# A change to a kernel

A Trainium2 kernel in raw Bass. Each change is traced through the code before it is run; then its result is given, and at the end why.

## The inputs

From the reference program:

~~~python
kernel_name = 'mk_recurrent_d2_jaxref_r4_d6d27f'
~~~

The reference program's inputs, by name, type and shape:

~~~text
L0_attn_x: float32 [4, 1024, 256]
L0_attn_proj_mat: float32 [16, 128]
L0_attn_wq: float32 [256, 256]
L0_attn_bq: float32 [256]
L0_attn_wk: float32 [256, 256]
L0_attn_bk: float32 [256]
L0_attn_wv: float32 [256, 256]
L0_attn_bv: float32 [256]
L0_attn_wo: float32 [256, 256]
L0_attn_bo: float32 [256]
L0_attn_ln1_g: float32 [256]
L0_attn_ln1_b: float32 [256]
L0_attn_w1: float32 [256, 1024]
L0_attn_b1: float32 [1024]
L0_attn_w2: float32 [1024, 256]
L0_attn_b2: float32 [256]
L0_attn_ln2_g: float32 [256]
L0_attn_ln2_b: float32 [256]
L0_ffn_W_r: float32 [256, 256]
L0_ffn_W_k: float32 [256, 256]
L0_ffn_W_v: float32 [256, 256]
L0_ffn_mu_r: float32 [256]
L0_ffn_mu_k: float32 [256]
L1_attn_W_in: float32 [1024, 256]
L1_attn_conv_w: float32 [512, 4]
L1_attn_conv_b: float32 [512]
L1_attn_W_xproj: float32 [48, 512]
L1_attn_W_dt: float32 [512, 16]
L1_attn_b_dt: float32 [512]
L1_attn_A_log: float32 [512, 16]
L1_attn_D_skip: float32 [512]
L1_attn_W_out: float32 [256, 512]
L1_ffn_gate_W: float32 [256, 8]
L1_ffn_gate_b: float32 [8]
L1_ffn_W1: float32 [8, 256, 512]
L1_ffn_b1: float32 [8, 512]
L1_ffn_W2: float32 [8, 512, 256]
L1_ffn_b2: float32 [8, 256]
L1_ffn_ln_gamma: float32 [256]
L1_ffn_ln_beta: float32 [256]
~~~

## The kernel

This version passes the check below. Parts that the changes do not touch are left out, as marked.

~~~python
import numpy as np
from contextlib import ExitStack
import concourse.bass as bass
from concourse import mybir
F32 = mybir.dt.float32
BF16 = mybir.dt.bfloat16
I32 = mybir.dt.int32
ALU = mybir.AluOpType
ACT = mybir.ActivationFunctionType
AX = mybir.AxisListType
B, L, D = 4, 1024, 256
P = 128
TB = L // P
NT = B * TB
KD = D // P
CH = 512
NC_ = L // CH
EPS = 1e-5
H, DH, M = 16, 16, 128
# ... lines 20 to 24 left out
E, HE = 8, 512
class Ring:
    def __init__(self, names, n):
        self.n = n
        self.of = {}
        self.uses = [0] * n
        for i, name in enumerate(names):
            s = i % n
            self.of[name] = (s, self.uses[s])
            self.uses[s] += 1
JOBS_A = (
# ... lines 36 to 43 left out
def phase_a(nc, g):
    ring = Ring(JOBS_A, 3)
    ctx = ExitStack()
    with ctx:
        def sb(name, shape, dt=F32):
            return ctx.enter_context(nc.sbuf_tensor(name, shape, dt))
        def sem(name):
            return ctx.enter_context(nc.semaphore(name))
# ... lines 52 to 60 left out
        ident = sb("ident_a", [P, P])
# ... lines 62 to 94 left out
        W = [ctx.enter_context(nc.psum_tensor(f"work{i}", [P, 2 * CH], F32)) for i in range(3)]
        kvp = ctx.enter_context(nc.psum_tensor("kvp", [P, CH], F32))
        atp = ctx.enter_context(nc.psum_tensor("atp", [P, CH], F32))
        sums = (kvp, atp)
        w_in = sem("w_in"); bias_in = sem("bias_in"); bias_split = sem("bias_split")
        zeroed = sem("zeroed"); prep = sem("prep")
        xin_in = sem("xin_in"); xres_in = sem("xres_in"); stored = sem("stored")
        full = [sem(f"full{i}") for i in range(3)]
# ... lines 103 to 108 left out
        h_ok = sem("h_ok"); mix_ok = sem("mix_ok"); th_ok = sem("th_ok")
        kr_ok = sem("kr_ok"); kact_ok = sem("kact_ok"); out_ok = sem("out_ok"); g_ok = sem("g_ok")
        x1_ok = sem("x1_ok"); xnT_ok = sem("xnT_ok"); lg_ok = sem("lg_ok")
        READ = {}
# ... lines 113 to 133 left out
        def slot(*job):
            return W[ring.of[job][0]]
        def wait_full(e, b, *job):
            s, use = ring.of[job]
            e.wait_ge(full[s], b * ring.uses[s] + use + 1)
        def wait_slot(e, b, *job):
            at = JOBS_A.index(job)
            if at >= 3:
                s, per, k = READ[JOBS_A[at - 3]]
                e.wait_ge(s, b * per + k)
        with nc.Block() as block:
            @block.sync
            def _(sp):
                def load(dst, src):
                    sp.dma_start(dst, src).then_inc(w_in, 16)
# ... lines 149 to 167 left out
                def batch(b, last):
                    sp.dma_start(xres[:, :, :], tokens(g["x"][b])).then_inc(xres_in, 16)
                    if not last:
                        sp.wait_ge(tr_ok, b * 6 + 4)
                        sp.dma_start(xin[:, :, :], tokens(g["x"][b + 1])).then_inc(xin_in, 16)
                    sp.wait_ge(x1_ok, b + 1)
                    sp.dma_start(tokens(g["x1_s"][b]), s1[:, :, :]).then_inc(stored, 16)
                    sp.wait_ge(xh_ok, b * 2 * TB + 2 * TB)
                    sp.dma_start(tokens(g["xn1_s"][b]), xh[:, :, :]).then_inc(stored, 16)
                    sp.wait_ge(xnT_ok, b * NC_ + NC_)
                    sp.dma_start(g["xn1T_s"][b], kr[:, :, :]).then_inc(stored, 16)
# ... lines 179 to 252 left out
                    def link(k):
                        n[0] += k
                        dv.wait_ge(dve, b * DVE_LINKS + n[0])
# ... lines 256 to 389 left out
            def _(pe):
# ... lines 391 to 394 left out
                def done(ins, *job):
                    ins.then_inc(full[ring.of[job][0]], 1)
# ... lines 397 to 419 left out
                with pe.Fori(0, B) as b:
# ... lines 421 to 433 left out
                    def key_turns(s):
# ... lines 435 to 438 left out
                        for tt in range(2):
                            for i in range(2):
                                r = 32 * (2 * j + i)
                                t = 2 * tp + tt
                                ins = mm(slot("kf", s)[:, i * CH + tt * 2 * M:i * CH + (tt + 1) * 2 * M],
# ... lines 444 to 446 left out
                    def query_turns(s):
                        mt, c, j, e = s // 8, s // 4 % 2, s // 2 % 2, s % 2
                        wait_slot(pe, b, "qf", s)
                        for i in range(2):
                            r = 32 * (2 * j + i)
                            ins = mm(slot("qf", s)[:, i * CH:(i + 1) * CH], proj[r:r + 32, e, :], qT[r:r + 32, mt, c * CH:(c + 1) * CH],
                                     start=True, stop=True)
                        done(ins, "qf", s)
                    def key_sums(s):
# ... lines 456 to 462 left out
                        for tt in range(2):
                            for i in range(2):
                                for cs, f in enumerate((fs, fc)):
                                    pair = mt * 4 + 2 * j + i
                                    r = 32 * (2 * i + cs)
                                    ins = mm(sums[g_ % 2][r:r + 32, 0:2 * M], v[:, 2 * tp + tt, pair * 2 * DH:(pair + 1) * 2 * DH],
# ... lines 469 to 471 left out
                    def turn_sums(g_):
                        pe.wait_ge(kvs_ok, b * 4 + g_ + 1)
                        for e in range(2):
                            ins = nc.tensor.transpose(sums[g_ % 2][:, (2 + e) * M:(3 + e) * M], kvs[:, e * M:(e + 1) * M], ident[:, :])
                        ins.then_inc(kv_turned, 1)
                    def attend(s):
# ... lines 478 to 484 left out
                        for cs, f in enumerate((fs, fc)):
                            for i in range(2):
                                a = 2 * j + i
                                ins = mm(atp[32 * a:32 * a + 32, :], kv[:, mt * 4 + a, e, cs, :], f[:, s % 2, i * CH:(i + 1) * CH],
# ... lines 489 to 511 left out
                    for c in range(NC_):
                        pe.wait_ge(tr_ok, b * 6 + 5 + c)
                        for q in range(MF // 2):
                            wait_slot(pe, b, "h", c, q)
                            for j in range(2):
                                m = 2 * q + j
                                for k in range(KD):
                                    ins = mm(slot("h", c, q)[:, j * CH:(j + 1) * CH], w1[:, k, m * P:(m + 1) * P],
                                             x2T[:, k, c * CH:(c + 1) * CH], start=(k == 0), stop=(k == KD - 1))
                            done(ins, "h", c, q)
                        pe.wait_ge(h_ok, b * MF + (c + 1) * MF // 2)
# ... lines 523 to 526 left out
                    for c in range(NC_):
                        pe.wait_ge(xh_ok, b * 2 * TB + TB + 4 * c + 4)
                        transposes(b, "xn", c, xh)
                    wait_slot(pe, b, "gate")
                    pe.wait_ge(xnT_ok, b * 2 + 2)
                    for t in range(TB):
                        out = slot("gate")[:, t * E:(t + 1) * E]
                        for k in range(KD):
                            mm(out, kr[:, k, t * P:(t + 1) * P], gate_w[:, k, :], start=(k == 0), stop=False)
                        ins = mm(out, ones3[:, :], bias3[:, 3 * D:3 * D + E], start=False, stop=True)
                    done(ins, "gate")
# ... lines 538 to 547 stand in the diff
        def sem(name):
# ... lines 549 to 744 stand in the diff
                    v_.tensor_tensor(bcr[:, :], bcr[:, :], bc2[:, :], ALU.subtract).then_inc(bc_split, 1)
# ... lines 746 to 883 stand in the diff
N1, N2 = E * HE // P, E * D // P
def phase_e(nc, g):
    with ExitStack() as ctx:
        def sb(name, shape, dt=F32):
            return ctx.enter_context(nc.sbuf_tensor(name, shape, dt))
        def sem(name):
            return ctx.enter_context(nc.semaphore(name))
        def ps(name, shape):
            return ctx.enter_context(nc.psum_tensor(name, shape, F32))
# ... lines 893 to 901 left out
        ident = sb("ident_e", [P, P])
# ... lines 903 to 906 left out
        def table(t, e, by_tile=True):
            at = taken[0]
            taken[0] += t * e
            return part[:, :, :].rearrange("p t d -> p (t d)")[:, at:at + t * e].rearrange("p (a b) -> p a b", b=e if by_tile else t)
# ... lines 911 to 933 left out
        w_ok = sem("e_w_ok"); c_ok = sem("e_const"); bs = sem("e_bias_split"); b_in = sem("e_bias_in")
        rt = sem("e_route"); rt_pe = sem("e_route_pe"); rt_act = sem("e_route_act"); rt_ok = sem("e_route_ok")
        zeroed = sem("e_zeroed"); tok_in = [sem(f"e_tok_in{q}") for q in range(NT // GROUP)]; sc = sem("e_scattered")
        got_in = [sem(f"e_got_in{q}") for q in range(NT // GROUP)]; part_ok = sem("e_part_ok"); boosted = sem("e_boosted")
        xs_in = [sem(f"e_xs_in{i}") for i in range(GROUP)]; t1 = sem("e_t1"); t1c = sem("e_t1c"); m1 = sem("e_m1"); m1c = sem("e_m1c")
        t2 = sem("e_t2"); t2c = sem("e_t2c"); m2 = sem("e_m2"); m2c = sem("e_m2c"); ys_out = [sem(f"e_ys_out{i}") for i in range(GROUP)]
        m_in = [sem(f"e_m_in{i}") for i in range(2)]; x1_in = sem("e_x1_in"); f_dve = sem("e_norm_chain"); f_n = sem("e_normed")
# ... lines 941 to 943 left out
        LOADS = 5 + 2 * E
# ... lines 945 to 967 left out
        with nc.Block() as block:
            @block.sync
            def _(sp):
                def load(dst, src):
                    sp.dma_start(dst, src).then_inc(w_ok, 16)
# ... lines 973 to 1085 left out
            def _(dv):
# ... lines 1087 to 1156 left out
                def link(ins, n=1):
                    ins.then_inc(f_dve, 1)
                    c[0] += 1
                    if n:
                        dv.wait_ge(f_dve, c[0])
# ... lines 1162 to 1180 left out
                def gated(q):
# ... lines 1182 to 1187 left out
                    v_.tensor_tensor(got[:, group(q), :], got[:, group(q), :], tok[:, group(q), :], ALU.add).then_inc(f_ok, 1)
                for q in range(NQ):
# ... lines 1190 to 1193 left out
                    v_.tensor_tensor(got[:, group(q), :], got[:, group(q), :], gb(1), ALU.add).then_inc(f_n, 1)
# ... lines 1195 to 1198 left out
            def _(pe):
                mm = nc.tensor.matmul
                pe.wait_ge(c_ok, 9)
                for r in range(2):
                    pe.wait_ge(rt, one_hot_at[r])
                    flat = oh[:, :, :].rearrange("p t e -> p (t e)")
                    mm(X0[:, 0:NT * E], tri[:, :], flat, start=True, stop=True).then_inc(rt_pe, 1)
                    mm(X1[:, 0:NT * E], ones[:, :], flat, start=True, stop=True).then_inc(rt_pe, 1)
                pe.wait_ge(rt_ok, 1)
                pe.wait_ge(b_in, 96)
                pe.wait_ge(w_ok, 16 * LOADS)
                def turned_in(r, q, i):
# ... lines 1211 to 1213 left out
                    for k in range(KD):
                        ins = nc.tensor.transpose(pT1[:, i % 2, k * P:(k + 1) * P], xs[:, i, k * P:(k + 1) * P], ident[:, :])
                    ins.then_inc(t1, 1)
                def hidden(r, q, i):
                    n = (r * NG + q) * GROUP + i
                    e = pe.value_load(texp[0:1, r, bass.ds(q * GROUP + i, 1)], min_val=0, max_val=E - 1)
                    pe.wait_ge(t1c, n + 3)
                    pe.wait_ge(m1c, n + 1)
                    for k in range(KD):
                        mm(pM1[:, i % 2, :], xsT[:, i % 2, k * P:(k + 1) * P], e_w1[:, k, bass.ds(e * HE, HE)], start=(k == 0), stop=False)
                    mm(pM1[:, i % 2, :], ones3[:, :], bias3[:, bass.ds(e * HE, HE)], start=False, stop=True).then_inc(m1, 1)
                def hidden_turned(r, q, i):
# ... lines 1226 to 1228 left out
                    for k in range(HE // P):
                        ins = nc.tensor.transpose(pT2[:, i % 2, k * P:(k + 1) * P], hs[:, i % 2, k * P:(k + 1) * P], ident[:, :])
                    ins.then_inc(t2, 1)
                def rows_out(r, q, i):
                    n = (r * NG + q) * GROUP + i
                    e = pe.value_load(texp[0:1, r, bass.ds(q * GROUP + i, 1)], min_val=0, max_val=E - 1)
                    pe.wait_ge(t2c, n + 3)
                    pe.wait_ge(m2c, n + 1)
                    for k in range(HE // P):
                        mm(pM2[:, i % 2, 0:D], hT[:, i % 2, k * P:(k + 1) * P], e_w2[:, k, bass.ds(e * D, D)], start=(k == 0), stop=False)
                    mm(pM2[:, i % 2, 0:D], ones3[:, :], bias3[:, bass.ds(e * D + E * HE, D)], start=False, stop=True).then_inc(m2, 1)
# ... lines 1240 to 1246 stand in the diff
        g["lg"] = lg
        phase_a(nc, g)
        phase_m(nc, g)
        phase_e(nc, g)
INPUTS = (
    [(n, "L0_attn_" + n, False) for n in ("bq", "bk", "ln1_g", "ln1_b", "ln2_g", "ln2_b", "b1", "bv", "bo", "b2",
                                          "wq", "wk", "wv", "wo", "w1", "w2", "x")]
    + [("proj", "L0_attn_proj_mat", False), ("mu_r", "L0_ffn_mu_r", False), ("mu_k", "L0_ffn_mu_k", False)]
    + [(f"W_{n}T", "L0_ffn_W_" + n, True) for n in "rkv"]
    + [(n + "T", "L1_attn_" + n, True) for n in ("W_in", "W_xproj", "W_dt", "W_out")]
    + [(n, "L1_attn_" + n, False) for n in ("A_log", "conv_w", "conv_b", "b_dt", "D_skip")]
# ... lines 1258 to 1260 left out
def kernel(**inputs):
# ... lines 1262 to 1269 left out
    for name, a in arrays.items():
        g[name[3:]] = nc.dram_tensor(name, a.shape, F32, kind="ExternalInput").ap()
    g["out"] = nc.dram_tensor("out", [B, L, D], F32, kind="ExternalOutput").ap()
# ... lines 1273 to 1275 left out
~~~

## The check

Each version is built for the chip and then run in the instruction-level simulator with its race detector on. The run must end, and the outputs must be finite and agree with the reference within bounds. A version can fail by a data race, a semaphore race, a deadlock, NaN or inf, wrong values, a read of memory that it has not written, or a refusal by the build. The simulator fills memory that was never written with NaN and refuses most reads of bytes that still belong to an earlier tile.

## Change 1, to the kernel above

~~~diff
--- before.py
+++ after.py
@@ -538,10 +538,13 @@
                     pe.wait_ge(lg_ok, b + 1)
 DI, NS, DC, DR = 512, 16, 4, 16
 KI = DI // P
-NO = NS // 2
-JOBS_M = [("in", j) for j in range(2 * KI)] + [("bc",)] + [("dt", m) for m in range(KI)]
+STEPS = KI * NS
+JOBS_M = [("x", 0), ("x", 1), ("conv", 0), ("x", 2), ("conv", 1), ("x", 3), ("conv", 2), ("conv", 3),
+          ("z", 0), ("z", 1), ("z", 2), ("z", 3), ("bc", 0), ("dt", 0)]
+NJ = len(JOBS_M)
+NC_BUF = 4
+NH = 3
 def phase_m(nc, g):
-    ring = Ring(JOBS_M, 3)
     with ExitStack() as ctx:
         def sb(name, shape, dt=F32):
             return ctx.enter_context(nc.sbuf_tensor(name, shape, dt))
@@ -549,196 +552,213 @@
             return ctx.enter_context(nc.semaphore(name))
         w_in = sb("mw_in", [P, KD, 2 * DI])
         w_bc = sb("mw_bc", [P, KI, 6 * NS + DR])
-        w_dt = sb("mw_dt", [DR, DI])
+        w_dt = sb("mw_dt", [DR + 1, DI])
         w_out = sb("mw_out", [P, KI, D])
         acol = sb("acol", [P, KI, NS])
         taps = sb("taps", [P, KI, DC])
-        vecs = sb("vecs", [P, 3, KI])
+        vecs = sb("vecs", [P, 2, KI])
         one = sb("one", [P, 1])
-        pick = sb("pick", [3 * 2 * NS, 2 * NS, P], BF16)
+        pick = sb("pick", [3 * 2 * NS, NS, P], BF16)
         ident = sb("ident_m", [P, P])
+        tapd = sb("tapd", [P, KI, DC, P])
+        skipd = sb("skipd", [P, KI, P])
         xT = sb("m_xT", [P, KD, L])
         xi = sb("m_xi", [P, KI, DC - 1 + L])
-        zs = sb("m_zs", [P, KI * L])
-        u = sb("m_u", [P, KI * L])
-        dt = sb("m_dt", [P, KI * L])
-        du = sb("m_du", [P, KI * L])
+        zs = sb("m_zs", [P, KI, L])
+        u = sb("m_u", [P, KI, L])
+        yT = sb("m_yT", [P, KI, L])
+        soft = sb("m_soft", [P, L])
+        dt = sb("m_dt", [P, 2, L])
+        du = sb("m_du", [P, 2, L])
         bcs = sb("m_bcs", [3 * 2 * NS, L], BF16)
         bc2 = sb("m_bc2", [3 * 2 * NS, L], BF16)
         bcr = sb("m_bcr", [3 * 2 * NS, L])
-        dr = sb("m_dr", [DR, L])
-        c_even = sb("m_c_even", [P, L])
-        c_odd = sb("m_c_odd", [P, L])
-        dA = sb("m_dA", [P, 2, L])
+        cf = sb("m_cf", [2 * NS, L])
+        dr = sb("m_dr", [2 * DR, L])
+        cb = sb("m_cb", [P, NC_BUF, L])
         dB = sb("m_dB", [P, 2, L])
-        soft = (dA, dB)
-        csb = (c_even, c_odd)
-        h = sb("m_h", [P, 2, L])
-        pr = sb("m_pr", [P, 2, L])
-        yT = sb("m_yT", [P, KI * L])
+        h = sb("m_h", [P, NH, L])
+        pr = sb("m_pr", [P, NH, L])
         so = sb("m_so", [P, TB, D])
         W = [ctx.enter_context(nc.psum_tensor(f"m_work{i}", [P, 2 * CH], F32)) for i in range(3)]
-        X = W[2]
-        b_slot = lambda s: W[2 * s % 3]
-        c_slot = lambda s: W[(2 * s + 1) % 3]
+        dA, Bp, X = W
         Y = ctx.enter_context(nc.psum_tensor("m_Y", [P, 2 * CH], F32))
-        w_ok = sem("m_w_in"); prep = sem("m_prep"); x_in = sem("m_x_in"); stored = sem("m_stored")
-        full = [sem(f"m_full{i}") for i in range(3)]
-        xi_ok = sem("m_xi_ok"); z_ok = sem("m_z_ok"); chain = sem("m_chain"); conv_ok = sem("m_conv_ok"); u_ok = sem("m_u_ok")
-        dr_ok = sem("m_dr_ok"); bcs_ok = sem("m_bcs_ok"); bc_split = sem("m_bc_split"); soft_ok = sem("m_soft"); log_ok = sem("m_log")
-        dt_ok = sem("m_dt_ok"); du_ok = sem("m_du_ok")
-        b_full = sem("m_b_full"); c_full = sem("m_c_full"); dA_ok = sem("m_dA_ok"); dB_ok = sem("m_dB_ok")
-        h_ok = sem("m_h_ok"); pr_ok = sem("m_pr_ok"); pr_used = sem("m_pr_used")
-        cs_ok = sem("m_c_copied"); pp_ok = sem("m_pool_product_ok")
-        y_ok = sem("m_y_ok"); yg_ok = sem("m_yg_ok"); o_full = sem("m_o_full"); o_ok = sem("m_o_ok")
-        READ = {("bc",): (bc_split, 5, 2)}
-        for m in range(KI):
-            READ["in", m] = (xi_ok, KI, m + 1)
-            READ["in", KI + m] = (z_ok, KI, m + 1)
-            READ["dt", m] = (dt_ok, KI + 2, m + 1)
-        def slot(*job):
-            return W[ring.of[job][0]]
-        def wait_full(e, b, *job):
-            s, use = ring.of[job]
-            e.wait_ge(full[s], b * ring.uses[s] + use + 1)
-        def wait_slot(e, b, *job):
-            at = JOBS_M.index(job)
-            if at >= 3:
-                s, per, k = READ[JOBS_M[at - 3]]
-                e.wait_ge(s, b * per + k)
-        LOADS = 13
+        w_ok = sem("m_w_in"); prep = sem("m_prep"); diag_ok = sem("m_diag"); a_ok = sem("m_a_ok"); x_in = sem("m_x_in")
+        c_st = sem("m_c_stored"); stored = sem("m_stored")
+        c_in = [sem(f"m_c_in{i}") for i in range(NC_BUF)]
+        job_full = sem("m_job_full"); dt_full = sem("m_dt_full"); o_full = sem("m_o_full")
+        xi_ok = sem("m_xi_ok"); u_ok = sem("m_u_ok"); z_ok = sem("m_z_ok"); dr_ok = sem("m_dr_ok"); cf_ok = sem("m_cf_ok")
+        bc_split = sem("m_bc_split"); bcs_ok = sem("m_bcs_ok")
+        soft_ok = sem("m_soft_ok"); dt_ok = sem("m_dt_ok"); du_ok = sem("m_du_ok")
+        b_full = sem("m_b_full"); dA_ok = sem("m_dA_ok"); dB_ok = sem("m_dB_ok")
+        h_ok = sem("m_h_ok"); pr_ok = sem("m_pr_ok"); y_full = sem("m_y_full"); yg_ok = sem("m_yg_ok"); o_ok = sem("m_o_ok")
+        def slot(i):
+            return W[i % 3]
+        LOADS = 14
         with nc.Block() as block:
             @block.sync
             def _(sp):
                 def load(dst, src):
                     sp.dma_start(dst, src).then_inc(w_ok, 16)
+                sp.dma_start(xT[:, :, :], g["xn1T_s"][0]).then_inc(x_in, 16)
                 load(w_in[:, :, :], g["W_inT"].rearrange("(k p) n -> p k n", p=P))
                 with nc.allow_non_contiguous_dma(reason="small weights, once"):
                     for i in range(3):
                         load(w_bc[:, :, 2 * NS * i:2 * NS * (i + 1)], g["W_xprojT"][:, DR:].rearrange("(k p) n -> p k n", p=P))
                     load(w_bc[:, :, 6 * NS:], g["W_xprojT"][:, 0:DR].rearrange("(k p) n -> p k n", p=P))
-                    load(w_dt[:, :], g["W_dtT"])
+                    load(w_dt[0:DR, :], g["W_dtT"])
+                    load(w_dt[DR:DR + 1, :], g["b_dt"].rearrange("(a n) -> a n", a=1))
                     load(w_out[:, :, :], g["W_outT"].rearrange("(k p) n -> p k n", p=P))
                     load(acol[:, :, :], g["A_log"].rearrange("(k p) n -> p k n", p=P))
                     load(taps[:, :, :], g["conv_w"].rearrange("(k p) n -> p k n", p=P))
-                    for i, n in enumerate(("conv_b", "b_dt", "D_skip")):
+                    for i, n in enumerate(("conv_b", "D_skip")):
                         load(vecs[:, i, :], g[n].rearrange("(k p) -> p k", p=P))
                     load(ident[:, :], g["ident"])
-                sp.dma_start(xT[:, :, :], g["xn1T_s"][0]).then_inc(x_in, 16)
-                def batch(b, last):
-                    if not last:
-                        sp.wait_ge(z_ok, b * KI + KI)
-                        sp.dma_start(xT[:, :, :], g["xn1T_s"][b + 1]).then_inc(x_in, 16)
+                    load(one[:, :], g["ident"][0:1, 0:1].to_broadcast([P, 1]))
+                def store_out(b):
                     sp.wait_ge(o_ok, b * 2 + 2)
                     sp.dma_start(g["m_s"][b].rearrange("(t p) d -> p t d", p=P), so[:, :, :]).then_inc(stored, 16)
-                with sp.Fori(0, B - 1) as b:
-                    batch(b, False)
-                batch(B - 1, True)
+                for b in range(B):
+                    sp.wait_ge(cf_ok, b + 1)
+                    sp.dma_start(g["c_s"][b], cf[NS:2 * NS, :]).then_inc(c_st, 16)
+                    sp.wait_ge(c_st, 16 * (b + 1))
+                    for i in range(STEPS):
+                        n = b * STEPS + i
+                        if n >= NC_BUF:
+                            sp.wait_ge(pr_ok, n - NC_BUF + 1)
+                        sp.dma_start(cb[:, n % NC_BUF, :], g["c_s"][b, i % NS:i % NS + 1, :].to_broadcast([P, L])).then_inc(c_in[n % NC_BUF], 16)
+                        if i == NS // 2 and b + 1 < B:
+                            sp.wait_ge(job_full, b * NJ + NJ)
+                            sp.dma_start(xT[:, :, :], g["xn1T_s"][b + 1]).then_inc(x_in, 16)
+                        if i == NS // 2 and b:
+                            store_out(b - 1)
+                store_out(B - 1)
                 sp.wait_ge(stored, 16 * B)
             @block.gpsimd
             def _(pool):
                 nc.gpsimd.memset(xi[:, :, 0:DC - 1], 0.0).then_inc(prep, 1)
-                nc.gpsimd.memset(one[:, :], 1.0).then_inc(prep, 1)
+                nc.gpsimd.memset(dr[:, :], 1.0).then_inc(prep, 1)
                 nc.gpsimd.memset(pick[:, :, :], 0.0).then_inc(prep, 1)
                 for i in range(3):
                     pool.wait_ge(prep, 3 + i)
                     nc.gpsimd.affine_select(out=pick[:, :, :], in_=pick[:, :, :], compare_op=ALU.not_equal, fill=1.0, base=-2 * NS * i,
-                                            pattern=[[-1, 2 * NS], [0, P]], channel_multiplier=1).then_inc(prep, 1)
-                with pool.Fori(0, B) as b:
-                    for m in range(KI):
-                        pool.wait_ge(dt_ok, b * (KI + 2) + KI + m // 2 + 1)
-                        nc.gpsimd.tensor_tensor(du[:, m * L:(m + 1) * L], dt[:, m * L:(m + 1) * L], u[:, m * L:(m + 1) * L],
-                                                ALU.mult).then_inc(du_ok, 1)
-                    with pool.Fori(0, KI) as m:
-                        n = b * KI + m
-                        for k in range(NO):
-                            s = 2 * k + 1
-                            pool.wait_ge(cs_ok, n * NO + k + 2)
-                            pool.wait_ge(pr_used, n * NS + s + 1)
-                            pool.wait_ge(h_ok, n * NS + s + 3)
-                            nc.gpsimd.tensor_tensor(pr[:, 1, :], h[:, 1, :], csb[k % 2][:, :], ALU.mult).then_inc(pp_ok, 1)
+                                            pattern=[[-1, NS], [0, P]], channel_multiplier=1).then_inc(prep, 1)
+                def drive(b, m):
+                    t = b * KI + m
+                    pool.wait_ge(dt_ok, t + 1)
+                    if t >= 2:
+                        pool.wait_ge(dB_ok, (t - 1) * NS)
+                    nc.gpsimd.tensor_tensor(du[:, t % 2, :], dt[:, t % 2, :], u[:, m, :], ALU.mult).then_inc(du_ok, 1)
+                for b in range(B):
+                    drive(b, 0)
+                    for i in range(STEPS):
+                        n = b * STEPS + i
+                        pool.wait_ge(c_in[n % NC_BUF], 16 * (n // NC_BUF) + 16)
+                        if n >= NH:
+                            pool.wait_ge(y_full, n - NH + 1)
+                        pool.wait_ge(h_ok, n + 1)
+                        nc.gpsimd.tensor_tensor(pr[:, n % NH, :], h[:, n % NH, :], cb[:, n % NC_BUF, :], ALU.mult).then_inc(pr_ok, 1)
+                        if i % NS == 10 and i // NS + 1 < KI:
+                            drive(b, i // NS + 1)
             @block.scalar
             def _(ac):
                 A = nc.scalar.activation
                 ac.wait_ge(w_ok, 16 * LOADS)
                 ac.wait_ge(prep, 6)
-                A(acol[:, :, :], acol[:, :, :], ACT.Exp).then_inc(prep, 1)
-                ac.wait_ge(prep, 8)
-                with ac.Fori(0, B) as b:
-                    for m in range(KI):
-                        wait_full(ac, b, "in", m)
-                        A(xi[:, m, DC - 1:], slot("in", m)[:, :], ACT.Identity).then_inc(xi_ok, 1)
-                    def gate_in(m):
-                        wait_full(ac, b, "in", KI + m)
-                        A(zs[:, m * L:(m + 1) * L], slot("in", KI + m)[:, :], ACT.Silu).then_inc(z_ok, 1)
-                    def conv_out(m):
-                        ac.wait_ge(conv_ok, b * KI + m + 1)
-                        A(u[:, m * L:(m + 1) * L], u[:, m * L:(m + 1) * L], ACT.Silu).then_inc(u_ok, 1)
-                    for m in range(KI):
-                        conv_out(m)
-                        gate_in(m)
-                    wait_full(ac, b, "bc")
-                    A(dr[:, :], slot("bc")[6 * NS:6 * NS + DR, :], ACT.Identity).then_inc(dr_ok, 1)
-                    for m in range(KI):
-                        wait_full(ac, b, "dt", m)
-                        A(soft[m // 2][:, m % 2, :], slot("dt", m)[:, :], ACT.Abs, bias=vecs[:, 1, m:m + 1]).then_inc(soft_ok, 1)
-                    for i in range(2):
-                        ac.wait_ge(soft_ok, b * 6 + 2 * i + 2)
-                        A(soft[i][:, :, :], soft[i][:, :, :], ACT.Exp, scale=-1.0).then_inc(soft_ok, 1)
-                    for i in range(2):
-                        ac.wait_ge(soft_ok, b * 6 + 5 + i)
-                        A(soft[i][:, :, :], soft[i][:, :, :], ACT.Ln, bias=one[:, :]).then_inc(log_ok, 1)
-                    ac.wait_ge(dt_ok, b * (KI + 2) + KI + 2)
-                    with ac.Fori(0, KI) as m:
-                        n = b * KI + m
-                        for s in range(NS):
-                            ac.wait_ge(h_ok, n * NS + s + 1)
-                            A(dA[:, s % 2, :], dt[:, bass.ds(m * L, L)], ACT.Exp, scale=acol[:, bass.ds(m, 1), s]).then_inc(dA_ok, 1)
-                            if s % 2:
-                                k = s // 2
-                                ac.wait_ge(c_full, n * NS + s + 1)
-                                ac.wait_ge(pp_ok, n * NO + k + 1)
-                                A(csb[k % 2][:, :], c_slot(s)[:, :], ACT.Identity).then_inc(cs_ok, 1)
+                nc.scalar.preload_act_table_set("natural_log_exp_and_others")
+                A(acol[:, :, :], acol[:, :, :], ACT.Exp).then_inc(a_ok, 1)
+                ac.wait_ge(a_ok, 2)
+                def softplus_tail(b, m, s):
+                    t = b * KI + m
+                    if s == 0:
+                        if m == 0:
+                            ac.wait_ge(job_full, b * NJ + NJ)
+                        else:
+                            ac.wait_ge(dt_full, b * (KI - 1) + m)
+                        if t:
+                            ac.wait_ge(dt_ok, t)
+                        A(soft[:, :], (slot(NJ - 1) if m == 0 else X)[:, :], ACT.Abs).then_inc(soft_ok, 1)
+                    elif s == 1:
+                        ac.wait_ge(soft_ok, 3 * t + 1)
+                        A(soft[:, :], soft[:, :], ACT.Exp, scale=-1.0).then_inc(soft_ok, 1)
+                    else:
+                        ac.wait_ge(soft_ok, 3 * t + 2)
+                        A(soft[:, :], soft[:, :], ACT.Ln, bias=one[:, :]).then_inc(soft_ok, 1)
+                def decay(b, i):
+                    n = b * STEPS + i
+                    m = i // NS
+                    ac.wait_ge(dt_ok, b * KI + m + 1)
+                    if i == 0:
+                        ac.wait_ge(bcs_ok, b + 1)
+                    if n:
+                        ac.wait_ge(h_ok, n)
+                    A(dA[:, :], dt[:, (b * KI + m) % 2, :], ACT.Exp, scale=acol[:, m, i % NS:i % NS + 1]).then_inc(dA_ok, 1)
+                for b in range(B):
+                    for j, (kind, m) in enumerate(JOBS_M):
+                        if kind == "dt":
+                            continue
+                        ac.wait_ge(job_full, b * NJ + j + 1)
+                        if kind == "x":
+                            A(xi[:, m, DC - 1:], slot(j)[:, :], ACT.Identity).then_inc(xi_ok, 1)
+                        elif kind == "conv":
+                            A(u[:, m, :], slot(j)[:, :], ACT.Silu, bias=vecs[:, 0, m:m + 1]).then_inc(u_ok, 1)
+                        elif kind == "z":
+                            A(zs[:, m, :], slot(j)[:, :], ACT.Silu).then_inc(z_ok, 1)
+                        else:
+                            A(dr[0:DR, :], slot(j)[6 * NS:6 * NS + DR, :], ACT.Identity).then_inc(dr_ok, 1)
+                            if b:
+                                ac.wait_ge(c_st, 16 * b)
+                            A(cf[:, :], slot(j)[0:2 * NS, :], ACT.Identity).then_inc(cf_ok, 1)
+                    nc.scalar.preload_act_table_set("natural_log_exp_and_others")
+                    for s in range(3):
+                        softplus_tail(b, 0, s)
+                    decay(b, 0)
+                    for i in range(1, STEPS):
+                        decay(b, i)
+                        m = i // NS
+                        if m + 1 < KI and 4 <= i % NS < 7:
+                            softplus_tail(b, m + 1, i % NS - 4)
             @block.vector
             def _(dv):
                 v_ = nc.vector
-                dv.wait_ge(prep, 7)
-                v_.tensor_scalar(acol[:, :, :], acol[:, :, :], -1.0, None, ALU.mult).then_inc(prep, 1)
-                v_.memset(h[:, 0, 0:1], 0.0).then_inc(y_ok, 1)
-                dv.wait_ge(y_ok, 1)
-                v_.memset(dB[:, 0, 0:1], 0.0).then_inc(dB_ok, 1)
-                v_.memset(pr[:, 0, 0:1], 0.0).then_inc(pr_ok, 1)
-                v_.memset(pr[:, 1, 0:1], 0.0).then_inc(pp_ok, 2)
-                v_.memset(dA[:, 0, 0:1], 0.0).then_inc(cs_ok, 1)
-                dv.wait_ge(dB_ok, 1)
-                v_.memset(h[:, 1, 0:1], 0.0).then_inc(pr_used, 2)
-                dv.wait_ge(pr_used, 2)
-                dv.wait_ge(pr_ok, 1)
-                dv.wait_ge(pp_ok, 2)
-                dv.wait_ge(cs_ok, 1)
-                for i in range(2):
-                    v_.memset(h[:, i, 1:2], 0.0).then_inc(h_ok, 1)
-                with dv.Fori(0, B) as b:
-                    n_ = [0]
-                    def link(k):
-                        n_[0] += k
-                        dv.wait_ge(chain, b * 3 * KI + n_[0])
-                    for m in range(KI):
-                        um = u[:, m * L:(m + 1) * L]
-                        dv.wait_ge(xi_ok, b * KI + m + 1)
-                        v_.tensor_scalar(um, xi[:, m, 0:L], taps[:, m, 0:1], vecs[:, 0, m:m + 1], ALU.mult, ALU.add).then_inc(chain, 1)
-                        link(1)
-                        for k in range(1, DC):
-                            i = v_.scalar_tensor_tensor(um, xi[:, m, k:k + L], taps[:, m, k:k + 1], um, ALU.mult, ALU.add)
-                            if k < DC - 1:
-                                i.then_inc(chain, 1)
-                                link(1)
-                            else:
-                                i.then_inc(conv_ok, 1)
-                    wait_full(dv, b, "bc")
-                    v_.tensor_copy(bcs[:, :], slot("bc")[0:96, :]).then_inc(bc_split, 1)
+                dv.wait_ge(a_ok, 1)
+                v_.tensor_scalar(acol[:, :, :], acol[:, :, :], -1.0, None, ALU.mult).then_inc(a_ok, 1)
+                for m in range(KI):
+                    for k in range(DC):
+                        v_.tensor_scalar(tapd[:, m, k, :], ident[:, :], taps[:, m, k:k + 1], None, ALU.mult).then_inc(diag_ok, 1)
+                    v_.tensor_scalar(skipd[:, m, :], ident[:, :], vecs[:, 1, m:m + 1], None, ALU.mult).then_inc(diag_ok, 1)
+                def step_of(b, m):
+                    t = b * KI + m
+                    if m == 0:
+                        dv.wait_ge(job_full, b * NJ + NJ)
+                        src = slot(NJ - 1)
+                    else:
+                        dv.wait_ge(dt_full, b * (KI - 1) + m)
+                        src = X
+                    dv.wait_ge(soft_ok, 3 * t + 3)
+                    if t >= 2:
+                        dv.wait_ge(dA_ok, (t - 1) * NS)
+                        dv.wait_ge(du_ok, t - 1)
+                    v_.scalar_tensor_tensor(dt[:, t % 2, :], src[:, :], 0.0, soft[:, :], ALU.max, ALU.add).then_inc(dt_ok, 1)
+                def times_b(b, i):
+                    n = b * STEPS + i
+                    t = b * KI + i // NS
+                    dv.wait_ge(b_full, n + 1)
+                    dv.wait_ge(du_ok, t + 1)
+                    v_.tensor_tensor(dB[:, n % 2, :], du[:, t % 2, :], Bp[:, :], ALU.mult).then_inc(dB_ok, 1)
+                def gate(b, m):
+                    t = b * KI + m
+                    dv.wait_ge(y_full, (t + 1) * NS)
+                    v_.tensor_tensor(yT[:, m, :], zs[:, m, :], Y[:, :], ALU.mult).then_inc(yg_ok, 1)
+                for b in range(B):
+                    at = JOBS_M.index(("bc", 0))
+                    src = slot(at)[0:96, :]
+                    dv.wait_ge(job_full, b * NJ + at + 1)
+                    if b:
+                        dv.wait_ge(b_full, b * STEPS)
+                    v_.tensor_copy(bcs[:, :], src).then_inc(bc_split, 1)
                     dv.wait_ge(bc_split, b * 5 + 1)
-                    v_.tensor_tensor(bcr[:, :], slot("bc")[0:96, :], bcs[:, :], ALU.subtract).then_inc(bc_split, 1)
+                    v_.tensor_tensor(bcr[:, :], src, bcs[:, :], ALU.subtract).then_inc(bc_split, 1)
                     dv.wait_ge(bc_split, b * 5 + 2)
                     v_.tensor_copy(bc2[:, :], bcr[:, :]).then_inc(bc_split, 1)
                     dv.wait_ge(bc_split, b * 5 + 3)
@@ -746,138 +766,153 @@
                     v_.tensor_copy(bcs[32:64, :], bc2[32:64, :]).then_inc(bc_split, 1)
                     dv.wait_ge(bc_split, b * 5 + 5)
                     v_.tensor_copy(bcs[64:96, :], bcr[64:96, :]).then_inc(bcs_ok, 1)
-                    for m in range(KI):
-                        dv.wait_ge(soft_ok, b * 6 + m + 1)
-                        v_.tensor_scalar(dt[:, m * L:(m + 1) * L], slot("dt", m)[:, :], vecs[:, 1, m:m + 1], 0.0,
-                                         ALU.add, ALU.max).then_inc(dt_ok, 1)
+                    step_of(b, 0)
+                    times_b(b, 0)
+                    for i in range(STEPS):
+                        n = b * STEPS + i
+                        m, s = divmod(i, NS)
+                        dv.wait_ge(dA_ok, n + 1)
+                        dv.wait_ge(dB_ok, n + 1)
+                        if n >= NH:
+                            dv.wait_ge(pr_ok, n - NH + 1)
+                        v_.tensor_tensor_scan(h[:, n % NH, :], dA[:, :], dB[:, n % 2, :], 0.0, ALU.mult, ALU.add).then_inc(h_ok, 1)
+                        if i + 1 < STEPS:
+                            times_b(b, i + 1)
+                        if m and s == 1:
+                            gate(b, m - 1)
+                        if m + 1 < KI and s == 8:
+                            step_of(b, m + 1)
+                    gate(b, KI - 1)
                     for i in range(2):
-                        both = dt[:, 2 * i * L:2 * (i + 1) * L]
-                        dv.wait_ge(dt_ok, b * (KI + 2) + KI)
-                        dv.wait_ge(log_ok, b * 2 + i + 1)
-                        v_.tensor_tensor(both, both, soft[i][:, :, :].rearrange("p s t -> p (s t)"), ALU.add).then_inc(dt_ok, 1)
-                    def times_b(m, s):
-                        n = b * KI + m
-                        dv.wait_ge(b_full, n * NS + s + 1)
-                        v_.tensor_tensor(dB[:, s % 2, :], du[:, bass.ds(m * L, L)], b_slot(s)[:, :], ALU.mult).then_inc(dB_ok, 1)
-                    def gate(m):
-                        n = b * KI + m
-                        dv.wait_ge(pr_used, n * NS + NS + 2)
-                        v_.scalar_tensor_tensor(yT[:, bass.ds(m * L, L)], u[:, bass.ds(m * L, L)], vecs[:, 2, bass.ds(m, 1)], Y[:, :],
-                                                ALU.mult, ALU.add).then_inc(y_ok, 1)
-                        dv.wait_ge(y_ok, n + 2)
-                        v_.tensor_tensor(yT[:, bass.ds(m * L, L)], yT[:, bass.ds(m * L, L)], zs[:, bass.ds(m * L, L)], ALU.mult).then_inc(yg_ok, 1)
-                    def tile(m, first):
-                        n = b * KI + m
-                        if first:
-                            dv.wait_ge(dt_ok, b * (KI + 2) + KI + 2)
-                        dv.wait_ge(du_ok, n + 1)
-                        times_b(m, 0)
-                        for s in range(NS):
-                            dv.wait_ge(dB_ok, n * NS + s + 2)
-                            dv.wait_ge(dA_ok, n * NS + s + 1)
-                            if s % 2:
-                                dv.wait_ge(pp_ok, n * NO + s // 2 + 2)
-                            v_.tensor_tensor_scan(h[:, s % 2, :], dA[:, s % 2, :], dB[:, s % 2, :], 0.0, ALU.mult, ALU.add).then_inc(h_ok, 1)
-                            if s < NS - 1:
-                                times_b(m, s + 1)
-                            if s == 1 and not first:
-                                gate(m - 1)
-                            if s % 2:
-                                continue
-                            dv.wait_ge(h_ok, n * NS + s + 3)
-                            dv.wait_ge(c_full, n * NS + s + 1)
-                            dv.wait_ge(pr_used, n * NS + s + 1)
-                            v_.tensor_tensor(pr[:, 0, :], h[:, 0, :], c_slot(s)[:, :], ALU.mult).then_inc(pr_ok, 1)
-                    tile(0, True)
-                    with dv.Fori(1, KI) as m:
-                        tile(m, False)
-                    gate(KI - 1)
-                    for i, o in enumerate((X, Y)):
                         dv.wait_ge(o_full, b * 2 + i + 1)
-                        if i == 0:
-                            dv.wait_ge(z_ok, b * KI + KI)
-                        v_.tensor_copy(so[:, 4 * i:4 * i + 4, :].rearrange("p t d -> p (t d)"), o[:, :]).then_inc(o_ok, 1)
-                    dv.wait_ge(stored, b * 16 + 16)
+                        if b and not i:
+                            dv.wait_ge(stored, b * 16)
+                        v_.tensor_copy(so[:, 4 * i:4 * i + 4, :].rearrange("p t d -> p (t d)"), Y[:, :]).then_inc(o_ok, 1)
             @block.tensor
             def _(pe):
                 mm = nc.tensor.matmul
                 pe.wait_ge(w_ok, 16 * LOADS)
                 pe.wait_ge(prep, 6)
-                def done(ins, *job):
-                    ins.then_inc(full[ring.of[job][0]], 1)
-                with pe.Fori(0, B) as b:
+                half = lambda ap, c: ap[:, c * CH:(c + 1) * CH]
+                def free(b, j):
+                    if j >= 3:
+                        kind, m = JOBS_M[j - 3]
+                        ok = {"x": xi_ok, "conv": u_ok, "z": z_ok}[kind]
+                        pe.wait_ge(ok, b * KI + m + 1)
+                    elif b:
+                        if j == 0:
+                            pe.wait_ge(h_ok, b * STEPS)
+                        elif j == 1:
+                            pe.wait_ge(dB_ok, b * STEPS)
+                        else:
+                            pe.wait_ge(dt_ok, b * KI)
+                def project(b, j, at):
+                    free(b, j)
                     pe.wait_ge(x_in, b * 16 + 16)
-                    for j in range(2 * KI):
-                        wait_slot(pe, b, "in", j)
-                        for c in range(NC_):
-                            for k in range(KD):
-                                ins = mm(slot("in", j)[:, c * CH:(c + 1) * CH], w_in[:, k, j * P:(j + 1) * P], xT[:, k, c * CH:(c + 1) * CH],
-                                         start=(k == 0), stop=(k == KD - 1))
-                        done(ins, "in", j)
+                    for c in range(NC_):
+                        for k in range(KD):
+                            ins = mm(half(slot(j), c), w_in[:, k, at:at + P], xT[:, k, c * CH:(c + 1) * CH],
+                                     start=(k == 0), stop=(k == KD - 1))
+                    ins.then_inc(job_full, 1)
+                def convolve(b, j, m):
+                    free(b, j)
+                    pe.wait_ge(xi_ok, b * KI + m + 1)
+                    pe.wait_ge(diag_ok, KI * (DC + 1))
+                    for c in range(NC_):
+                        for k in range(DC):
+                            ins = mm(half(slot(j), c), tapd[:, m, k, :], xi[:, m, c * CH + k:c * CH + k + CH],
+                                     start=(k == 0), stop=(k == DC - 1))
+                    ins.then_inc(job_full, 1)
+                def rows_bc(b, j):
+                    free(b, j)
                     pe.wait_ge(u_ok, b * KI + KI)
-                    wait_slot(pe, b, "bc")
                     for c in range(NC_):
                         for k in range(KI):
-                            ins = mm(slot("bc")[0:6 * NS + DR, c * CH:(c + 1) * CH], w_bc[:, k, :], u[:, k * L + c * CH:k * L + (c + 1) * CH],
+                            ins = mm(half(slot(j), c)[0:6 * NS + DR, :], w_bc[:, k, :], u[:, k, c * CH:(c + 1) * CH],
                                      start=(k == 0), stop=(k == KI - 1))
-                    done(ins, "bc")
+                    ins.then_inc(job_full, 1)
+                def rates(b, m, dst, ok):
                     pe.wait_ge(dr_ok, b + 1)
-                    for m in range(KI):
-                        wait_slot(pe, b, "dt", m)
-                        for c in range(NC_):
-                            ins = mm(slot("dt", m)[:, c * CH:(c + 1) * CH], w_dt[:, m * P:(m + 1) * P], dr[:, c * CH:(c + 1) * CH],
-                                     start=True, stop=True)
-                        done(ins, "dt", m)
-                    def spread(dst, row, ok):
-                        for c in range(NC_):
-                            ins = mm(dst[:, c * CH:(c + 1) * CH], pick[:, row, :], bcs[:, c * CH:(c + 1) * CH], start=True, stop=True)
-                        ins.then_inc(ok, 1)
-                    def add_state(n, s):
-                        if s == 0:
-                            pe.wait_ge(y_ok, n + 1)
-                        if s % 2:
-                            pe.wait_ge(pp_ok, n * NO + s // 2 + 3)
-                        else:
-                            pe.wait_ge(pr_ok, n * NO + s // 2 + 2)
-                        for c in range(NC_):
-                            ins = mm(Y[:, c * CH:(c + 1) * CH], ident[:, :], pr[:, s % 2, c * CH:(c + 1) * CH],
-                                     start=(s == 0), stop=(s == NS - 1), skip_group_check=True)
-                        ins.then_inc(pr_used, 1)
-                    def tile(m, first):
-                        n = b * KI + m
-                        if first:
-                            pe.wait_ge(bcs_ok, b + 1)
-                            pe.wait_ge(dt_ok, b * (KI + 2) + KI)
-                        pe.wait_ge(dB_ok, n * NS + 1)
-                        spread(b_slot(0), 0, b_full)
-                        pe.wait_ge(cs_ok, n * NO + 1)
-                        spread(c_slot(0), NS, c_full)
-                        pe.wait_ge(pr_ok, n * NO + 1)
-                        for s in range(NS):
-                            if s < NS - 1:
-                                if s % 2:
-                                    pe.wait_ge(pr_ok, n * NO + (s - 1) // 2 + 2)
-                                elif s:
-                                    pe.wait_ge(cs_ok, n * NO + (s - 2) // 2 + 2)
-                                spread(b_slot(s + 1), s + 1, b_full)
-                                pe.wait_ge(dB_ok, n * NS + s + 2)
-                                spread(c_slot(s + 1), NS + s + 1, c_full)
-                            if s:
-                                add_state(n, s - 1)
-                            elif not first:
-                                add_state(n - 1, NS - 1)
-                    tile(0, True)
-                    with pe.Fori(1, KI) as m:
-                        tile(m, False)
-                    add_state(b * KI + KI - 1, NS - 1)
-                    pe.wait_ge(yg_ok, b * KI + KI)
-                    for i, o in enumerate((X, Y)):
-                        for t in range(4):
-                            for k in range(KI):
-                                at = k * L + (4 * i + t) * P
-                                ins = mm(o[:, t * D:(t + 1) * D], yT[:, at:at + P], w_out[:, k, :], start=(k == 0), stop=(k == KI - 1))
-                        ins.then_inc(o_full, 1)
-                    pe.wait_ge(o_ok, b * 2 + 2)
+                    for c in range(NC_):
+                        ins = mm(half(dst, c), w_dt[:, m * P:(m + 1) * P], dr[0:DR + 1, c * CH:(c + 1) * CH], start=True, stop=True)
+                    ins.then_inc(ok, 1)
+                def prologue(b, j):
+                    kind, m = JOBS_M[j]
+                    if kind == "x":
+                        project(b, j, m * P)
+                    elif kind == "z":
+                        project(b, j, DI + m * P)
+                    elif kind == "conv":
+                        convolve(b, j, m)
+                    elif kind == "bc":
+                        rows_bc(b, j)
+                    else:
+                        free(b, j)
+                        rates(b, m, slot(j), job_full)
+                def spread(b, i):
+                    n = b * STEPS + i
+                    if i == 0:
+                        pe.wait_ge(bcs_ok, b + 1)
+                        pe.wait_ge(dt_ok, b * KI + 1)
+                    elif n:
+                        pe.wait_ge(dB_ok, n)
+                    for c in range(NC_):
+                        ins = mm(half(Bp, c), pick[:, i % NS, :], bcs[:, c * CH:(c + 1) * CH], start=True, stop=True)
+                    ins.then_inc(b_full, 1)
+                def skip_term(b, m):
+                    if m:
+                        pe.wait_ge(yg_ok, b * KI + m)
+                    elif b:
+                        pe.wait_ge(o_ok, 2 * b)
+                    for c in range(NC_):
+                        mm(half(Y, c), skipd[:, m, :], u[:, m, c * CH:(c + 1) * CH], start=True, stop=False, skip_group_check=True)
+                def add_state(b, i):
+                    n = b * STEPS + i
+                    pe.wait_ge(pr_ok, n + 1)
+                    for c in range(NC_):
+                        ins = mm(half(Y, c), ident[:, :], pr[:, n % NH, c * CH:(c + 1) * CH],
+                                 start=False, stop=(i % NS == NS - 1), skip_group_check=True)
+                    ins.then_inc(y_full, 1)
+                def project_out(b, i):
+                    if i == 0:
+                        pe.wait_ge(yg_ok, b * KI + KI)
+                    else:
+                        pe.wait_ge(o_ok, b * 2 + 1)
+                    for t in range(4):
+                        for k in range(KI):
+                            at = (4 * i + t) * P
+                            ins = mm(Y[:, t * D:(t + 1) * D], yT[:, k, at:at + P], w_out[:, k, :], start=(k == 0), stop=(k == KI - 1))
+                    ins.then_inc(o_full, 1)
+                for j in range(NJ):
+                    prologue(0, j)
+                for b in range(B):
+                    spread(b, 0)
+                    for i in range(STEPS):
+                        m, s = divmod(i, NS)
+                        if i + 1 < STEPS:
+                            spread(b, i + 1)
+                        if s == 0 and m:
+                            add_state(b, i - 1)
+                        elif s == 2:
+                            skip_term(b, m)
+                            add_state(b, i - 2)
+                            add_state(b, i - 1)
+                        elif s > 2:
+                            add_state(b, i - 1)
+                        if s == 3 and m + 1 < KI:
+                            rates(b, m + 1, X, dt_full)
+                    if b + 1 < B:
+                        prologue(b + 1, 0)
+                        prologue(b + 1, 1)
+                    add_state(b, STEPS - 1)
+                    project_out(b, 0)
+                    if b + 1 < B:
+                        prologue(b + 1, 2)
+                        prologue(b + 1, 3)
+                    project_out(b, 1)
+                    if b + 1 < B:
+                        for j in range(4, NJ):
+                            prologue(b + 1, j)
 NTILE = 40
 S = NTILE * P
 GROUP = 4
@@ -1240,7 +1275,7 @@
                 for r in range(2):
                     pipeline(pe, r, turned_in, hidden, hidden_turned, rows_out)
 def blocks(nc, g):
-    for name, shape in (("x1_s", [B, L, D]), ("xn1_s", [B, L, D]), ("xn1T_s", [B, P, KD, L]), ("m_s", [B, L, D]),
+    for name, shape in (("x1_s", [B, L, D]), ("xn1_s", [B, L, D]), ("xn1T_s", [B, P, KD, L]), ("m_s", [B, L, D]), ("c_s", [B, NS, L]),
                         ("xs_s", [S, D]), ("y0_s", [S, D]), ("y1_s", [S, D]), ("part_s", [NT // 4, 4 * P, D])):
         g[name] = nc.dram_tensor(name, shape, F32).ap()
     with nc.sbuf_tensor("lg", [P, NT, E], F32) as lg:
~~~

### Trace

1. The hunks in order.
- Constants: `JOBS_M` becomes 14 jobs, with `STEPS` = 64, `NJ` = 14, `NC_BUF` = 4, `NH` = 3. The per-slot ring is dropped.
- Buffers: `tapd`, `skipd`, `soft`, `cf`, `cb` and a 17-row `w_dt` are added. `dt`/`du` get two slots and `h`/`pr` three. `dA, Bp, X = W` now lie in PSUM.
- Semaphores: one `job_full` replaces `full`. `c_in` has one per `cb` slot.
- Sync: C goes through DRAM `c_s` and is broadcast back. `xT` and `so` transfers are interleaved.
- GpSimd: every product with C. Scalar: `softplus_tail`, `decay`. Vector: diagonals, `step_of`, `times_b`, scan, `gate`. Tensor: convolution and skip as matmuls, and the next batch's prologue overlapped.
- `blocks`: declares `c_s`.

2. Loads and constants. `w_in` 1, `w_bc` 4, `w_dt` 2, `w_out`, `acol`, `taps`, `vecs` 2, `ident`, `one`: 14 = `LOADS`. `prep` gets three memsets and three selects, 6. `a_ok` gets Exp then negation, 2. `diag_ok` gets 4·(4+1) = 20, the value `convolve` waits for. Row 16 of `dr` stays 1.0 from the memset and meets `b_dt` in row 16 of `w_dt`. `pick` selects rows s, 32+s and 64+s for s below 16, which are the three split parts of B.

3. Space. The larger terms are xi 16432, zs, u, yT and cb 16384 each, h and pr 12288 each. The full list adds to 199316 bytes, plus `lg` 1024, against about 212992 usable. PSUM is four tensors of two banks, exactly eight. Both fit.

4. Prologue slots. Job j uses `W[j % 3]`. `free(b, 3)` waits x0, j=4 x1, j=5 conv0, j=6 x2, j=7 conv1, j=8 x3, then conv2, conv3, z0, z1, z2 for j=9 to 13. Each of those has one ScalarE reader, and the kind-to-semaphore map matches the order of increments. Job 12 (`bc`) is in `dA`, job 13 (`dt`) in `Bp`, job 11 (z3) in `X`. Is z3 read before `rates(b, 1, X, dt_full)`? `dr_ok >= b+1` is incremented by ScalarE after z3, and the Trainium skill calls that queue strict FIFO. Closed.

5. Handover to the scan. `decay(b, 0)` overwrites `dA` after `bcs_ok >= b+1`, hence after both VectorE reads of the bc slot; ScalarE's own reads precede it, with its `soft_ok` waits in between. `spread(b, 0)` overwrites `Bp` after `dt_ok >= 4b+1`, and `step_of` itself waited for `soft_ok >= 3t+3`, so Abs is done as well.

6. Scan pipeline. Step 0: `spread(0)`, `times_b(0)`, `decay(0)`, scan into `h[0]`, product into `pr[0]`. Step 3: the scan waits `pr_ok >= 1` before reusing `h[0]`; GpSimd waits `y_full >= 1` before reusing `pr[0]`. PE at i=2 issues `skip_term`, then states 0 and 1, so `y_full` reaches 2. At i=16 it adds state 15; VectorE's `gate(0, 0)` at i=17 waits 16; PE at i=18 first spreads 19, waiting `dB_ok >= 19`, given by `times_b(18)` before that gate. Then `yg_ok >= 1` and states 16 and 17. No cycle at the turn.

7. Rates. PE issues `rates(b, m+1)` at s=3, ScalarE runs the tail at s=4, 5, 6, VectorE runs `step_of` at s=8, GpSimd runs `drive` at s=10, and `times_b` of the next tile needs it at s=15. For t=2, `dA_ok >= 16` and `du_ok >= 1` protect `dt[0]`, and `dB_ok >= 16` protects `du[0]`. `soft` waits `dt_ok >= t`. Rewriting `X` at i=19 follows a `spread` wait of `dB_ok >= 20`, which comes after `step_of(1)`.

8. C broadcast. SP stores `cf[16:32]`, waits `c_st`, then loads. At n=4 it waits `pr_ok >= 1` before refilling `cb[0]`; GpSimd waits `16*(4//4)+16 = 32` on `c_in[0]`. With one semaphore per buffer, two outstanding loads cannot mix counts. `cf` of batch 1 waits `c_st >= 16`.

9. Batch end. Jobs 0, 1 and 2 of the next batch wait `h_ok`, `dB_ok` and `dt_ok` at 64, 64 and 4. The final scan needs only `pr_ok >= 61`, so `add_state(63)` being issued later does not block it. `xT` is refilled at i=8 after `job_full >= 14`. Conv 0 rewrites `u` only after PE passed `pr_ok >= 64`, behind GpSimd's last `drive`. `project_out` waits `yg_ok >= 4`, then `o_ok >= 1`; its groups in one Y bank are finished one after another. `so` waits `stored >= 16` in batch 1, given at SP's i=8. Each is closed.

10. Accumulation and values. `skip_term` starts both halves of Y, and states 0 to 15 follow without start. The gate multiplies by `zs` after state 15. The conv bias enters Silu. `dt` is max(x, 0) plus ln(1+exp(-|x|)). All match the removed arithmetic.

11. Operands. `times_b`, the scan, `gate` and `step_of` each have one PSUM tensor and one SBUF tensor. ScalarE writes `dA` in fp32. GpSimd touches only SBUF.

12. Is there an unordered pair on the bc slot? ScalarE runs `A(cf[:, :], slot(j)[0:2 * NS, :], ACT.Identity)` while VectorE runs `v_.tensor_copy(bcs[:, :], src)` on rows 0:96. In batch 0 both wait only for `job_full`. The removed code kept ScalarE on rows 96:112, another quadrant. The Trainium skill says two engines reading one bank and quadrant together collide on the chip. Both accesses are reads, so the bytes stay the same; a detector of memory races needs a write in the pair. Whether the simulator counts read against read is not shown.

13. Weighing. Counts, reuse distances and handovers all close, and no wait cycle appears. The riskiest new access is the `cf` read of quadrant 0 beside VectorE's reads. Against writers it is closed by the `job_full` wait before it and by `decay`'s `bcs_ok` wait after it; only a read-against-read bank rule could reject it. The forecast is a pass, with B as the main alternative.

Verdict before the run: it passes the check (chance of passing: 60 in 100).

### Result

The version failed with a data race.

~~~text
PsumBankConflict: PSUM bank conflict (core 0): Activation READ(m_work0) and the earlier DVE READ(m_work0) both use PSUM bank 0, partitions 0-31, and nothing orders them: the earlier instruction is DVE instruction #1134 and engine Activation is only synchronized with DVE instructions through #1133.
Prior Instruction I-5655 : DVE TensorCopy wait:S[m_job_full]>=13 out=[dt.bfloat16@m_bcs_set:[[1024, 96], [1, 1024]]] in=[dt.float32@m_work0_set:[[1024, 96], [1, 1024]]]  update:S[m_bc_split]++1
Current Instruction I-4659 : ACT Activation out=[dt.float32@m_cf_set:[[1024, 32], [1, 1024]]] in=[dt.float32@m_work0_set:[[1024, 32], [1, 1024]], 0, 1, 0] func=ActivationFunctionType.Identity  update:S[m_cf_ok]++1
~~~

## Trying a fix

Step 12 found this pair: the `cf` Activation reads `m_work0` bank 0, partitions 0-31, beside VectorE's TensorCopy #1134, while ScalarE is synchronized only through #1133. ScalarE must wait for both VectorE reads, the second increment of `bc_split`; the `dr` read stays clear in quadrant 3.

~~~diff
--- before.py
+++ after.py
@@ -707,4 +707,5 @@
                         else:
                             A(dr[0:DR, :], slot(j)[6 * NS:6 * NS + DR, :], ACT.Identity).then_inc(dr_ok, 1)
+                            ac.wait_ge(bc_split, b * 5 + 2)
                             if b:
                                 ac.wait_ge(c_st, 16 * b)
~~~

`bc_split` reaches `b * 5 + 2` when the subtract, the second and last VectorE read of the slot, completes. The later three increments of a batch follow a wait for those two. VectorE needs nothing from `cf` to get there, so no cycle arises, and no space is added. The other shared PSUM reads, Abs and `step_of`, are already ordered by `soft_ok`. The remaining risk is a fault that this first stop hid in the long scan or in the batch overlap. Chance of passing: 80 in 100.

The patched version passed the check.

The pass confirms that ordering the `cf` read after both VectorE reads removes the conflict and that it hid no second fault the check can find; the patched version was not run on a chip. The patch cures the fault. It gives up the overlap of these reads, and it also holds the store of `cf` and ScalarE's later instructions until both VectorE reads are done. "ScalarE must wait" is too strong: the reverse order, with VectorE waiting for the `cf` read, would also separate them.

## Why change 1 failed

The checker counts a read against a read when two engines use one PSUM bank and 32-partition quadrant with nothing ordering them. The Trainium skill's PSUM page states the same rule. In the kernel before the change, ScalarE read only rows 96:112 of the bc job, a different quadrant from VectorE's 0:96.

A chip could be harmed too: by the same page, ScalarE and VectorE reads that overlap there raise `PSUM_COLLISION` and mostly return wrong data.

The trace in hindsight. Step 12 reached the exact pair and even cited the collision rule, then let it go with "Both accesses are reads, so the bytes stay the same; a detector of memory races needs a write in the pair." Both halves were assumed. The PSUM page includes reads against reads and says colliding readers mostly get wrong data, so the bytes delivered need not stay right. The run reports a pair of reads, so this detector needs no write in the pair.

Step 13 was right that the reads are closed against writers and named a read-against-read bank rule as the one thing left, but it still forecast a pass with that rule on the PSUM page. It also credited `decay`'s `bcs_ok` wait with covering the `cf` read: that wait covers VectorE's reads, not ScalarE's own.

The other counts hold on recount: 14 loads, 199316 bytes, the job-to-slot map, and the scan's waits at i=17 to 19. The patched version leaves them as they were and passes.

To carry over. When a change gives a PSUM tile a second reader on another engine, check each shared bank and 32-partition quadrant for an ordering between the two engines, even if both only read; a common wait on the producer does not supply it.
